# A change to a kernel

A Trainium2 kernel in raw Bass. Each change is traced through the code before it is run; then its result is given, and at the end why.

## The inputs

The reference program's inputs, by name, type and shape:

~~~text
x: float32 [8, 128, 128]
ctx_768: float32 [8, 77, 96]
g_xattn: float32 [2]
g_ffn: float32 [2]
L0_xattn_Wq: float32 [128, 1024]
L0_xattn_Wk: float32 [96, 1024]
L0_xattn_Wv: float32 [96, 1024]
L0_xattn_Wout: float32 [1024, 128]
L0_xattn_bout: float32 [128]
L0_ffn_Wr: float32 [128, 8]
L0_ffn_W1: float32 [8, 128, 512]
L0_ffn_W3: float32 [8, 128, 512]
L0_ffn_W2: float32 [8, 512, 128]
L1_xattn_Wq: float32 [128, 1024]
L1_xattn_Wk: float32 [96, 1024]
L1_xattn_Wv: float32 [96, 1024]
L1_xattn_Wo: float32 [1024, 128]
L1_xattn_bo: float32 [128]
L1_ffn_w_router: float32 [128, 8]
L1_ffn_w_gating: float32 [128, 8]
L1_ffn_w_gate: float32 [8, 128, 512]
L1_ffn_w_up: float32 [8, 128, 512]
L1_ffn_w_down: float32 [8, 512, 128]
~~~

## The kernel

This version passes the check below. Parts that the changes do not touch are left out, as marked.

~~~python
from contextlib import ExitStack
import numpy as np
import concourse.bass as bass
from concourse import mybir
F32 = mybir.dt.float32
F32R = mybir.dt.float32r
BF16 = mybir.dt.bfloat16
U32 = mybir.dt.uint32
ALU = mybir.AluOpType
ACT = mybir.ActivationFunctionType
AX = mybir.AxisListType
P = 128
D = 128
C = 96
B, S, M = 8, 128, 77
T = B * S
TT = T // P
KEYS = B * M
KT = -(-KEYS // P)
KLAST = KEYS - (KT - 1) * P
H0, DH0 = 8, 128
H1, DH1 = 16, 64
E, F = 8, 512
FT = F // P
TOPK = 2
CAP = max(1, -(-T * TOPK * 5 // (4 * E)))
SLOTS = E * CAP
EPS = 1e-5
BANK = 512
SCALE0 = 1.5 * DH0 ** -0.5
SCALE1 = DH1 ** -0.5
def f32(ap):
    return ap.bitcast(F32)
class Split:
    def __init__(self, hi, lo):
        self.hi, self.lo = hi, lo
    def __getitem__(self, at):
        return Split(self.hi[at], self.lo[at])
    def view(self, pattern, **sizes):
        return Split(self.hi.rearrange(pattern, **sizes), self.lo.rearrange(pattern, **sizes))
def matmul3(pe, out, lhsT, rhs, start=True, stop=True):
    pe.matmul(out, lhsT.hi, rhs.hi, start=start, stop=False)
    pe.matmul(out, lhsT.hi, rhs.lo, start=False, stop=False)
    return pe.matmul(out, lhsT.lo, rhs.hi, start=False, stop=stop)
# ... lines 45 to 49 left out
    def sb(self, name, shape, dt=F32):
        return self.stack.enter_context(self.nc.sbuf_tensor("sb_" + name, shape, dt))
    def split(self, name, shape):
        return Split(self.sb(name + "_hi", shape, F32R)[:], self.sb(name + "_lo", shape, F32R)[:])
    def sem(self, name):
        self.sems.append(self.stack.enter_context(self.nc.semaphore(name)))
        return self.sems[-1]
def wait(eng, sem, value):
    if not (isinstance(value, int) and value <= 0):
        eng.wait_ge(sem, value)
class Steps:
    def __init__(self, sem):
        self.sem, self.n = sem, 0
# ... lines 63 to 79 left out
def layernorm_stats(dve, step, x, stats, moments, tiles=range(TT)):
    for t in tiles:
        last = dve.bn_stats(stats[:, t, :], x[:, t, :])
    step(last)
    for t in tiles:
        last = dve.bn_aggr(moments[:, t, :], stats[:, t, :])
    step(last)
def layernorm_variance(dve, moments, variance_eps):
    return dve.tensor_scalar(variance_eps[:], moments[:, :, 1], EPS, None, ALU.add)
def layernorm_apply(dve, x, moments, rstd, xn, done):
    for t in range(TT):
        dve.tensor_scalar(xn[:, t, :], x[:, t, :], moments[:, t, 0:1], rstd[:, t:t + 1],
                          ALU.subtract, ALU.mult).then_inc(done, 1)
def prepare0(core, g, io):
    nc = core.nc
    with ExitStack() as stack:
# ... lines 96 to 101 left out
        wqT, wkT, wvT = (c.split(n, [P, H0, w]) for n, w in (("wq0T", D), ("wk0T", C), ("wv0T", C)))
# ... lines 103 to 105 left out
        xn = c.sb("xn_first", [P, TT, D])
        stats, moments = g.stats, g.moments
        var_eps = c.sb("ln_var0", [P, TT])
        rstd = c.sb("ln_rstd0", [P, TT])
# ... lines 110 to 114 left out
        var_done, rstd_done, xn_done = c.sem("a_var"), c.sem("a_rstd"), c.sem("a_xn")
        pe_done, hi_done, lo_done = c.sem("a_pe"), c.sem("a_hi"), c.sem("a_lo")
        wout_hi, wout_lo = c.sem("a_wouthi"), c.sem("a_woutlo")
        WQ, WK, CTX, QK, WV = range(5)
        KEY = [5, 6, 7, 8, 11, 12, 13, 14]
        VO, XN = 9, 10
        V0 = 15
        JOBS = V0 + KT
        WARM = {WQ: 14, QK: 8, KEY[0]: 4}
        def slot(j):
            return g.psum[:, 2 * (j % 4):2 * (j % 4) + 2, :].rearrange("p b n -> p (b n)")
        def evacuation(j):
# ... lines 127 to 143 left out
            rows = P if kt < KT - 1 else KLAST
# ... lines 145 to 162 left out
        def _(act):
# ... lines 164 to 168 left out
            for j in range(JOBS):
# ... lines 170 to 172 left out
                ps, to, factor = evacuation(j)
# ... lines 174 to 193 left out
        def _(dve):
            step = Chain(dve, g.dve_steps)
            dve.memset(warm[:], 0.0).then_inc(warm_done, 1)
            for j in range(JOBS):
# ... lines 198 to 204 left out
                ps, to, factor = evacuation(j)
# ... lines 206 to 212 left out
        def _(pe):
            pe.wait_ge(warm_done, 1)
            for j in range(JOBS):
# ... lines 216 to 221 left out
                if j == CTX:
                    pe.wait_ge(loaded["ctx"], 32)
                    for kt in range(KT):
                        rows = P if kt < KT - 1 else KLAST
                        last = pe.transpose(ps[0:C, kt * P:kt * P + rows], ctx_rows[0:rows, kt, :],
                                            g.ident[0:rows, 0:rows])
                elif j in (WQ, WK, WV):
                    name, w, rows = {WQ: ("wq", wq, D), WK: ("wk", wk, C), WV: ("wv", wv, C)}[j]
# ... lines 230 to 253 left out
                else:
                    pe.wait_ge(lo_done, VO + 1)
                    kt = j - V0
                    rows = P if kt < KT - 1 else KLAST
# ... lines 258 to 262 left out
PAIR = 2
# ... lines 264 to 270 left out
        last = dve.bn_aggr(g.moments[:, t, :], g.stats[:, t, :])
# ... lines 272 to 276 left out
def route_power(pool, g, p):
    r = g.route
    pool.wait_ge(r.var_done, p + 1)
    pool.tensor_tensor(r.rstd[:, tiles_of(p)], r.var[:, tiles_of(p)], g.minus_half[:, tiles_of(p)],
                       ALU.pow).then_inc(r.rstd_done, 1)
# ... lines 282 to 290 left out
        last = pe.transpose(r.turned_ps[:, i * P:(i + 1) * P], r.xn[:, p * PAIR + i, :], g.ident[:])
# ... lines 292 to 301 left out
        last = pe.matmul(r.logits_ps[:, i, :], r.xnT[:, i * P:(i + 1) * P], r.wr[:], start=True, stop=True)
# ... lines 303 to 311 left out
        last = dve.max(r.top[:, t, :], r.logits[:, t, :])
# ... lines 313 to 317 left out
        last = dve.max_index(r.index[:, t, :], r.top[:, t, :], r.logits[:, t, :])
# ... lines 319 to 323 left out
def route_choose(dve, g, p):
    r = g.route
    at = tiles_of(p)
    dve.wait_ge(r.expert_done, p + 1)
    for k in range(TOPK):
        last = dve.tensor_tensor(r.chosen[:, k, at, :], r.lane[:],
                                 r.expert[:, at, k:k + 1].to_broadcast([P, PAIR, E]), ALU.is_equal)
    last.then_inc(r.chosen_done, 1)
def route_counted(eng, g, p):
    r = g.route
    at = tiles_of(p)
# ... lines 335 to 360 left out
        last = dve.tensor_tensor(r.places[:, k], r.pos_ps(p), r.chosen[:, k, tiles_of(p), :], ALU.mult)
# ... lines 362 to 366 left out
def route_over(dve, own, g, p):
    r = g.route
    at = tiles_of(p)
# ... lines 370 to 372 left out
def route_address(eng, own, g, p):
    r = g.route
    at = tiles_of(p)
# ... lines 376 to 384 left out
def route_scatter(pool, g, t, k):
    r = g.route
    pool.wait_ge(r.at_done, t // PAIR + 1)
    pool.indirect_dma_start(
        out=g.expert_in, out_offset=bass.IndirectOffsetOnAxis(ap=r.scatter_at[:, k, t:t + 1], axis=0),
        in_=r.xn[:, t, :], in_offset=None, bounds_check=SLOTS - 1,
        oob_is_err=False).then_inc(r.scattered, 16)
def alloc_routing(core, g):
# ... lines 393 to 396 left out
    r.xn, r.xnT = core.sb("xn0", [P, TT, D]), core.sb("xn0T", [D, PAIR * P])
    r.var, r.rstd = core.sb("ln_var1", [P, TT]), core.sb("ln_rstd1", [P, TT])
# ... lines 399 to 402 left out
    r.index, r.expert = core.sb("top_index", [P, TT, 8], U32), core.sb("top_expert", [P, TT, TOPK])
# ... lines 404 to 407 left out
        core.sb(n, [P, TOPK, TT]) for n in ("pos", "over", "slot_base", "where_to"))
# ... lines 409 to 417 left out
    r.back_ps, r.turned_ps = bank[:, 0:PAIR * D], bank[:, PAIR * D:PAIR * D + PAIR * P]
    r.logits_ps = bank[:, 0:PAIR * E].rearrange("p (t e) -> p t e", e=E)
    def pos_ps(p):
        at = g.psum[:, 0, :] if p == TT // PAIR - 2 else bank
        return at[:, PAIR * E:2 * PAIR * E].rearrange("p (t e) -> p t e", e=E)
    r.pos_ps = pos_ps
def attention0(core, g, io):
    nc = core.nc
    with ExitStack() as stack:
# ... lines 427 to 432 left out
        pad_done, r = c.sem("b_pad"), g.route
        scores_done, max_done, exp_done = c.sem("b_scores"), c.sem("b_max"), c.sem("b_exp")
        recip_done, norm_done = c.sem("b_recip"), c.sem("b_norm")
        turned, hi_done, lo_done = c.sem("b_turned"), c.sem("b_hi"), c.sem("b_lo")
# ... lines 437 to 456 left out
            return turn - 1 if 0 < turn < TURNS else None
        def late(turn):
            return turn - 2 if turn > 1 else None
        block = stack.enter_context(nc.Block())
# ... lines 461 to 466 stand in the diff
                    sp.dma_start(g.weights1[j][i][0:rows, :], io[name][:, i * F:(i + 1) * F]
                                 ).then_inc(g.weights1_loaded[j], 16)
        @block.gpsimd
        def _(pool):
# ... lines 471 to 483 left out
            def step(turn, s):
                if exists(turn, s - 2):
# ... lines 486 to 488 left out
                    pool.tensor_tensor(w, w, rden[:, u % 4:u % 4 + 1].to_broadcast([P, KEYS]),
                                       ALU.mult).then_inc(norm_done, 1)
                if turn == 0 and s == 3:
                    own(pool.tensor_scalar(r.gated_bias[:], g.bias0[:], g.gates[:, 0:1], None, ALU.mult))
                if turn == 0 and s in (5, 7, 9, 11):
                    at = tiles_of((s - 5) // 2)
                    own.need()
                    pool.tensor_tensor(g.x[:, at, :], g.x[:, at, :],
                                       r.gated_bias[:].unsqueeze(1).to_broadcast([P, PAIR, D]),
                                       ALU.add).then_inc(r.biased, 1)
# ... lines 499 to 529 left out
        def _(pe):
            def values_product(turn, u, a, b):
                h = (u // 2) % H0
                for kt in range(a, b):
                    rows = P if kt < KT - 1 else KLAST
# ... lines 535 to 611 left out
        def _(dve):
            own = Own(dve, g.dve_steps)
            def step(turn, s):
# ... lines 615 to 619 left out
                if exists(turn, s - 2):
                    u = s - 2
                    for i, (a, b) in enumerate(CHUNKS):
                        dve.wait_ge(hi_done, unit(turn, u) * 2 + i + 1)
                        dve.tensor_tensor(weightsT[(u // 2) % 2].lo[:, a:b, u % 2, :],
                                          turned_bank(i)[:, 0:(b - a) * P].rearrange("p (k q) -> p k q", q=P),
                                          f32(weightsT[(u // 2) % 2].hi[:, a:b, u % 2, :]),
                                          ALU.subtract).then_inc(lo_done, 1)
# ... lines 628 to 631 left out
                if s == 5 and exists(turn, s - 6):
                    at = tiles_of(turn - 1)
                    dve.wait_ge(back_done, turn)
                    dve.wait_ge(r.biased, turn)
                    dve.scalar_tensor_tensor(out=g.x[:, at, :], in0=back_ps.rearrange("p (t d) -> p t d", d=D),
                                             scalar=g.gates[:, 0:1], in1=g.x[:, at, :],
                                             op0=ALU.mult, op1=ALU.add).then_inc(r.x_done, 1)
# ... lines 639 to 677 left out
def load_expert(sp, io, names, e, raw, loaded, which=(0, 1, 2)):
# ... lines 679 to 687 left out
SLOT_TILES = [(0, 112), (112, 216), (216, CAP)]
NSLOT = len(SLOT_TILES)
CREDIT = 16
FIRST_SLOTS, LIKE_SLOTS = SLOT_TILES[0][1], SLOT_TILES[1][1] - SLOT_TILES[1][0]
def move_slots(queue, dram, e, tile, sem, to_dram):
    for src, dst in ((dram[bass.ds(e * CAP, FIRST_SLOTS), :], tile[0:FIRST_SLOTS, 0, :]),
                     (dram[bass.ds(e * CAP + FIRST_SLOTS, 2 * LIKE_SLOTS), :].rearrange("(s p) d -> p s d", s=2),
                      tile[0:LIKE_SLOTS, 1:NSLOT, :])):
        if to_dram:
# ... lines 697 to 704 stand in the diff
    cuts = [first] + [b * M for b in range(1, B) if first < b * M < end] + [end]
    return [(a // M, a % M, z - a, a - first) for a, z in zip(cuts, cuts[1:])]
def values_stored_by(n):
    return 16 * sum(len(value_segments(m)) for m in range(n % VALUE_RING, n + 1, VALUE_RING))
def value_rows(n):
    return P if n // 2 < KT - 1 else KLAST
def value_product(pe, g, n, ps):
    kt, odd = n // 2, n % 2
    for i in range(2):
        first = odd * (H1 // 2) + 4 * i
        last = matmul3(pe, ps[0:value_rows(n), i, :], g.ctxT[:, kt * P:kt * P + value_rows(n)],
                       g.vo1[:, first:first + 4, :].view("p h d -> p (h d)"))
    return last
def value_copy(act, g, n, ps):
    if n >= VALUE_RING:
        act.wait_ge(g.values_stored[n % VALUE_RING], values_stored_by(n - VALUE_RING))
    return act.copy(g.staged_values[n % VALUE_RING][0:value_rows(n)].rearrange("p h d -> p (h d)"),
                    ps[0:value_rows(n)].rearrange("p b n -> p (b n)"))
def store_values(sp, g, n):
    for b, k, rows, at in value_segments(n):
        sp.dma_start(g.values1[b].rearrange("(h o k) d -> o k h d", o=2, k=M)[n % 2, k:k + rows],
                     g.staged_values[n % VALUE_RING][at:at + rows]).then_inc(g.values_stored[n % VALUE_RING], 16)
def wait_values(sp, g, b):
    end = ((b + 1) * M - 1) // P * 2 + 2
    for n in range(max(0, end - VALUE_RING), end):
        sp.wait_ge(g.values_stored[n % VALUE_RING], values_stored_by(n))
def dispatch(core, g, io):
# ... lines 732 to 769 stand in the diff
            sp.wait_ge(r.scattered, 16 * TT * TOPK)
            for i in range(2):
# ... lines 772 to 810 stand in the diff
            def evacuate(j):
                ps, to, factor = evacuation(j)
                dve.wait_ge(hi_done, j + 1)
                if factor == 1.0:
                    dve.tensor_tensor(to.lo, ps, f32(to.hi), ALU.subtract).then_inc(lo_done, 1)
                else:
                    for o in range(2):
                        last = dve.scalar_tensor_tensor(out=to.lo[:, o], in0=ps[:, o], scalar=factor,
                                                        in1=f32(to.hi[:, o]), op0=ALU.mult, op1=ALU.subtract)
                    last.then_inc(lo_done, 1)
            for t in range(last_pair * PAIR, TT):
# ... lines 822 to 845 stand in the diff
            step(dve.tensor_copy(g.gather_at[:], where_from[:]))
            dve.wait_ge(second_done, 1)
            step(dve.tensor_scalar(total[:], second[:], 1.0, 1e-12, ALU.add, ALU.add))
            step(dve.reciprocal(g.token_weights[:, 0, :], total[:]))
            step(dve.tensor_tensor(g.token_weights[:, 1, :], second[:], g.token_weights[:, 0, :], ALU.mult))
            step(dve.tensor_scalar(r.over[:], r.over[:], -1.0 / (1 << 16), 1.0, ALU.mult, ALU.add))
            step(dve.tensor_tensor(g.token_weights[:], g.token_weights[:], r.over[:], ALU.mult))
# ... lines 853 to 898 stand in the diff
        c = core.scope(stack)
        TILES, NT, FIRST, LIKE = SLOT_TILES, NSLOT, FIRST_SLOTS, LIKE_SLOTS
        parts = [[c.split(f"ews{i}_{n}", [P, F]) for n in range(3)] for i in range(2)]
        tokensT = [c.split(f"etokT{i}", [D, CAP]) for i in range(2)]
        silu = [c.sb(f"esilu{i}", [P, CAP]) for i in range(2)]
# ... lines 904 to 910 stand in the diff
        stored = g.experts_stored
        turned, turned_hi, turned_lo = c.sem("d_turned"), c.sem("d_turnedhi"), c.sem("d_turnedlo")
        up_done, silu_done, mult_done = c.sem("d_up"), c.sem("d_silu"), c.sem("d_mult")
        hid_hi, hid_lo = c.sem("d_hidhi"), c.sem("d_hidlo")
        down_done, result_done = c.sem("d_down"), c.sem("d_result")
        down_copied, back_done = c.sem("d_downout"), c.sem("d_back")
        def turns(step, engine):
            for i in range(2):
                step(0, i)
            with engine.Fori(1, E // 2 - 1) as turn:
                for i in range(2):
                    step(turn, i)
            step(E // 2 - 1, 0)
            step(E // 2 - 1, 1, ahead=False)
# ... lines 925 to 928 left out
        turned_ps = g.psum[:, 4, 0:CAP]
        back_ps = g.psum[:, 7, 0:NT * D].rearrange("p (s d) -> p s d", d=D)
        def before(turn, i):
            return isinstance(turn, int) and turn * 2 + i < 0
# ... lines 933 to 951 stand in the diff
                i = i % 2
                return pool.tensor_tensor(parts[i][n].lo, raw[i][n][:], f32(parts[i][n].hi), ALU.subtract)
            def up_low(turn, i, n):
                e = turn * 2 + i
# ... lines 956 to 958 left out
            def step(turn, i, ahead=True):
                e = turn * 2 + i
                if ahead:
                    for n in range(2):
                        up_low(turn, i + 1, n)
                wait(pool, down_done, e - 1)
                pool.wait_ge(down_w_hi, e + 1)
                low(i, 2).then_inc(down_w_lo, 1)
# ... lines 967 to 970 left out
        def _(act):
            def split_weight(turn, i, n):
# ... lines 973 to 979 left out
                act.copy(parts[i % 2][n].hi, raw[i % 2][n][:]).then_inc(down_w_hi if n == 2 else up_w_hi, 1)
            def tokens_hi(turn, i):
                act.wait_ge(turned, turn * 2 + i + 1)
                act.copy(tokensT[i % 2].hi, turned_ps).then_inc(turned_hi, 1)
            def hidden_high(turn, i, f):
# ... lines 985 to 990 left out
                act.copy(hid[i % 2].hi[:, f, :], hidden[f % 2][:]).then_inc(hid_hi, 1)
# ... lines 992 to 1025 left out
        def _(dve):
# ... lines 1027 to 1049 left out
            def step(turn, i, ahead=True):
                e = turn * 2 + i
                for f in range(FT):
                    n = e * FT + f
                    if f == 0:
                        copy_down(turn, i - 2)
                        hidden_low(turn, i - 1, FT - 1)
                    if f == 2:
                        copy_result(turn, i - 2)
                    dve.wait_ge(silu_done, n + 1)
                    wait(dve, hid_lo, n - 1)
                    dve.tensor_tensor(hidden[f % 2][:], silu[f % 2][:], up_bank(f, 1), ALU.mult).then_inc(mult_done, 1)
                    if f == 2 and ahead:
                        tokens_lo(turn, i + 1)
                    if f > 0:
                        hidden_low(turn, i, f - 1)
# ... lines 1066 to 1070 left out
            dve.tensor_tensor(parts[0][1].lo, raw[0][1][:], f32(parts[0][1].hi), ALU.subtract).then_inc(up_w_lo, 1)
# ... lines 1072 to 1078 left out
        def _(pe):
            def transposes(turn, i):
# ... lines 1081 to 1086 left out
                last.then_inc(turned, 1)
# ... lines 1088 to 1108 left out
            def step(turn, i, ahead=True):
                e = turn * 2 + i
                pe.wait_ge(up_w_lo, e * 2 + 2)
                pe.wait_ge(turned_lo, e + 1)
                for f in range(FT):
                    n = e * FT + f
                    wait(pe, mult_done, n - 1)
                    for which in range(2):
                        last = matmul3(pe, up_bank(f, which), parts[i][which][:, f * P:(f + 1) * P], tokensT[i])
                    last.then_inc(up_done, 1)
                    down(turn, i - 1, f)
                    if f == 0 and ahead:
                        transposes(turn, i + 1)
                    if f == 1:
                        back(turn, i - 2)
            pe.sem_inc(result_done, 1)
            transposes(0, 0)
            turns(step, pe)
            for f in range(FT):
                down(E // 2, -1, f)
            for i in range(2):
                back(E // 2, i - 2)
def combine(core, g, io):
    nc = core.nc
# ... lines 1133 to 1155 stand in the diff
            return slice(d * T // 2, (d + 1) * T // 2)
# ... lines 1157 to 1162 stand in the diff
                pool.wait_ge(g.experts_stored[i], CREDIT + 32 * (E // 2))
            for t in range(TT):
                for k in range(TOPK):
                    pool.indirect_dma_start(
# ... lines 1167 to 1174 stand in the diff
                pool.tensor_tensor(g.x[:, t, :], g.x[:, t, :], gated_bias[:], ALU.add)
# ... lines 1176 to 1195 stand in the diff
                act.copy(g.xn1T.hi[:, half(d)], turned_ps(d)).then_inc(x_hi, 1)
        @block.vector
# ... lines 1198 to 1211 stand in the diff
                                                  scalar=g.token_weights[:, k, t:t + 1], in1=g.x[:, t, :],
# ... lines 1213 to 1249 stand in the diff
def load_values(sp, g, b, i):
    rows = g.values1.rearrange("b n d -> (b n) d")[bass.ds(b * N1, N1), :]
    sp.dma_start(g.raw_values[i][:, 0:NT1 - 1, :],
                 rows[0:(NT1 - 1) * P, :].rearrange("(t p) d -> p t d", p=P)).then_inc(g.values_loaded[i], 16)
    sp.dma_start(g.raw_values[i][0:LAST1, NT1 - 1, :], rows[(NT1 - 1) * P:N1, :]).then_inc(g.values_loaded[i], 16)
def attention1(core, g, io):
    nc = core.nc
    with ExitStack() as stack:
        c = core.scope(stack)
        NT, LAST = NT1, LAST1
# ... lines 1260 to 1270 left out
        v_hi, v_lo = c.sem("e_vhi"), c.sem("e_vlo")
        scores_done, max_done, sub_done, exp_done = (c.sem("e_" + n) for n in ("scores", "max", "sub", "exp"))
        den_done, rden_done, norm_done = c.sem("e_den"), c.sem("e_rden"), c.sem("e_norm")
        turned, hi_done, lo_done = c.sem("e_turned"), c.sem("e_hi"), c.sem("e_lo")
# ... lines 1275 to 1292 left out
        def turns(step, engine):
            for turn in range(B // 2 + 1):
                for i in range(2):
                    step(turn, i, turn < B // 2, turn > 0)
# ... lines 1297 to 1303 left out
            def step(turn, i, new, old):
                if new and old:
                    b = turn * 2 + i
                    wait_values(sp, g, b)
                    sp.wait_ge(v_lo, b - 1)
                    load_values(sp, g, b, i)
# ... lines 1310 to 1313 left out
        def _(pool):
            for i in range(2):
                pool.memset(weights[i][:, N1:NT * P], 0.0).then_inc(pad_done, 1)
            def step(turn, i, new, old):
                if not middle(turn, i, new):
                    return
                b = turn * 2 + i - 1
                j = buffer_before(i)
                pool.wait_ge(rden_done, b + 1)
                pool.tensor_tensor(by_head[j], by_head[j], rden[:].unsqueeze(2).to_broadcast([P, H1, M]),
                                   ALU.mult).then_inc(norm_done, 1)
                pool.wait_ge(v_hi, b + 1)
                pool.tensor_tensor(value_low(j), raw_values[j][:], f32(value_high(j)), ALU.subtract).then_inc(v_lo, 1)
# ... lines 1327 to 1352 left out
        def _(dve):
            def normalise(b, i):
                dve.wait_ge(exp_done, b * 2 + 2)
                dve.tensor_reduce(paired(den), shifted(i % 2), AX.X, ALU.add).then_inc(den_done, 1)
                dve.wait_ge(den_done, b + 1)
                wait(dve, norm_done, b)
                dve.reciprocal(rden[:], den[:]).then_inc(rden_done, 1)
            def step(turn, i, new, old):
# ... lines 1361 to 1381 left out
                if old:
                    dve.wait_ge(pv_done, b)
                    rows = g.x[:, b - 2, :]
# ... lines 1385 to 1391 left out
        def _(pe):
            def step(turn, i, new, old):
# ... lines 1394 to 1410 left out
                if old:
                    pe.wait_ge(v_lo, b - 1)
                    wait(pe, x_done, b - 1)
                    for p, (a, z) in enumerate(CHUNKS):
                        pe.wait_ge(lo_done, (b - 2) * NC + p + 1)
                        for t in range(a, z):
                            rows = P if t < NT - 1 else LAST
# ... lines 1418 to 1426 left out
def experts1(core, g, io, out):
    nc = core.nc
    with ExitStack() as stack:
        c = core.scope(stack)
        HALF = T // 2
        HT = TT // 2
# ... lines 1433 to 1473 left out
        xn, stats, moments = c.sb("xn2", [P, TT, D]), g.stats, g.moments
        var_eps, rstd = c.sb("ln_var3", [P, TT]), c.sb("ln_rstd3", [P, TT])
        r_loaded, var_done, rstd_done, r_hi, r_lo = (c.sem("f_" + n) for n in ("rld", "var", "rstd", "rhi", "rlo"))
        xn_done, turned, x_hi, x_lo = (c.sem("f_" + n) for n in ("xn", "turned", "xhi", "xlo"))
        def turned_ps(d):
            return g.psum[:, d, :]
        def turns(step, engine):
            for i in range(2):
                step(0, i)
            with engine.Fori(1, E // 2 - 1) as turn:
                for i in range(2):
                    step(turn, i)
            for i in range(2):
                step(E // 2 - 1, i)
            step(E // 2, 0, drain=True)
        def first(turn, i):
            return isinstance(turn, int) and turn == 0 and i == 0
        def ahead(turn, i):
# ... lines 1492 to 1498 left out
            def step(turn, i, drain=False):
                if drain:
                    return
                e = turn * 2 + i
                if isinstance(turn, int) and turn == 0:
                    if i == 0:
                        sp.wait_ge(mixT_done, 1)
                        sp.dma_start(g.mix.rearrange("e (t p) -> (e t) p", p=P), mixT[:]).then_inc(mix_stored, 16)
                        sp.wait_ge(mix_stored, 16)
                    load_spread(e, i)
                    return
                sp.wait_ge(up_w_lo, e - 1)
                sp.wait_ge(down_w_lo, e - 1)
                load_expert(sp, io, LAYER1_EXPERTS, e, raw[i], w_loaded[i])
                sp.wait_ge(mixed_done, (e - 1) * 2)
                load_spread(e, i)
# ... lines 1515 to 1600 left out
        def _(dve):
# ... lines 1602 to 1669 left out
            for n in range(4):
                dve.wait_ge(back_done, n + 1)
                wait(dve, x_done, n - 1)
                rows = g.x[:, n % 2 * HT:(n % 2 + 1) * HT, :]
# ... lines 1674 to 1676 left out
        def _(pe):
            def step(turn, i, drain=False):
# ... lines 1679 to 1681 left out
                for u in range(UNITS):
# ... lines 1683 to 1696 left out
                    if first(turn, i) and u == 4:
                        pe.wait_ge(mix_done, 1)
                        pe.transpose(mixT_ps, mix[:].rearrange("p e t -> p (e t)"), g.ident[:]).then_inc(mix_turned, 1)
# ... lines 1700 to 1710 left out
            for t in range(TT):
                pe.wait_ge(xn_done, t + 1)
                last = pe.transpose(turned_ps(t // HT)[:, t % HT * P:(t % HT + 1) * P], xn[:, t, :], g.ident[:])
                if t % HT == HT - 1:
                    last.then_inc(turned, 1)
# ... lines 1716 to 1721 left out
            for d in range(2):
                pe.wait_ge(sum_done, (E - 2) * 2 + d + 1)
                for t in range(HT):
                    at = d * HALF + t * P
# ... lines 1726 to 1732 left out
def alloc(core, nc):
# ... lines 1734 to 1736 left out
    g.psum = core.stack.enter_context(nc.psum_tensor("ps_all", [P, 8, BANK], F32))
    g.x = core.sb("x", [P, TT, D])
    g.stats, g.moments = core.sb("ln_stats", [P, TT, 6]), core.sb("ln_moments", [P, TT, 2])
    g.ident = core.sb("ident", [P, P])
    g.zeros = core.sb("zeros", [P, 4 * D])
    g.minus_half = core.sb("minus_half", [P, TT])
# ... lines 1743 to 1746 left out
    flat = [w for pair in g.expert_w for w in pair]
    g.weights1 = [flat[0:2], flat[2:4], flat[4:6]]
    g.weights1_loaded = [core.sem(f"ld_weights1_{j}") for j in range(3)]
# ... lines 1750 to 1754 left out
    g.gather_at = core.sb("gather_at", [P, TOPK, TT], U32)
    g.token_weights = core.sb("token_weights", [P, TOPK, TT])
    g.ctxT = core.split("ctxT", [C, KEYS])
    g.expert_in = nc.dram_tensor("expert_in", [SLOTS, D], F32, kind="Internal").ap()
    g.expert_out = nc.dram_tensor("expert_out", [SLOTS, D], F32, kind="Internal").ap()
    g.values1 = nc.dram_tensor("values1", [B, H1 * M, D], F32, kind="Internal").ap()
    g.mix = nc.dram_tensor("mix", [E, T], F32, kind="Internal").ap()
# ... lines 1762 to 1769 stand in the diff
    io = dict(io)
    io["x"] = io["x"].rearrange("b s d -> (b s) d")
    io["ctx"] = io["ctx_768"].rearrange("b m c -> (b m) c")
    with ExitStack() as stack:
        core = Core(nc, stack)
# ... lines 1775 to 1782 left out
        with ExitStack() as layer1:
            c1 = core.scope(layer1)
            g.folds = c1.sb("folds", [P, 4 * H1 * D], F32R)
            part = [g.folds[0:C, i * H1 * D:(i + 1) * H1 * D] for i in range(4)]
# ... lines 1787 to 1792 stand in the diff
            g.raw_values = [c1.sb(f"vraw{i}", [P, NT1, D]) for i in range(2)]
            g.keys1 = c1.split("keys1", [D, B, H1, M])
            combine(core, g, io)
            attention1(core, g, io)
        experts1(core, g, io, out.rearrange("b s d -> (b s) d"))
_INS = ["x", "ctx_768", "g_xattn", "g_ffn",
        "L0_xattn_Wq", "L0_xattn_Wk", "L0_xattn_Wv", "L0_xattn_Wout", "L0_xattn_bout",
        "L0_ffn_Wr", "L0_ffn_W1", "L0_ffn_W3", "L0_ffn_W2",
        "L1_xattn_Wq", "L1_xattn_Wk", "L1_xattn_Wv", "L1_xattn_Wo", "L1_xattn_bo",
# ... lines 1802 to 1806 left out
    arrays, io = {}, {}
# ... lines 1808 to 1810 left out
        io[name] = nc.dram_tensor(f"in_{name}_dram", a.shape, mybir.dt.from_np(a.dtype), kind="ExternalInput").ap()
# ... lines 1812 to 1815 left out
~~~

## The check

Each version is built for the chip and then run in the instruction-level simulator with its race detector on. The run must end, and the outputs must be finite and agree with the reference within bounds. A version can fail by a data race, a semaphore race, a deadlock, NaN or inf, wrong values, a read of memory that it has not written, or a refusal by the build. The simulator fills memory that was never written with NaN and refuses most reads of bytes that still belong to an earlier tile.

## Change 1, to the kernel above

~~~diff
--- before.py
+++ after.py
@@ -461,6 +461,7 @@
         @block.sync
         def _(sp):
             sp.dma_start(r.wr[:], io["L0_ffn_Wr"]).then_inc(r.wr_loaded, 16)
+            sp.dma_start(g.wo1[:], io["L1_xattn_Wo"].rearrange("(t p) d -> p t d", p=P)).then_inc(g.wo1_loaded, 16)
             for j, name in enumerate(("L1_xattn_Wq", "L1_xattn_Wk", "L1_xattn_Wv")):
                 rows = io[name].shape[0]
                 for i in range(2):
@@ -697,8 +698,8 @@
             src, dst = dst, src
         queue.dma_start(dst, src).then_inc(sem, 16)
 VALUE_JOBS = 2 * KT
-EARLY_VALUES = 4
-VALUE_RING = 4
+EARLY_VALUES = 6
+VALUE_RING = 6
 def value_segments(n):
     first = n // 2 * P
     end = min(first + P, KEYS)
@@ -732,38 +733,43 @@
     nc = core.nc
     with ExitStack() as stack:
         c = core.scope(stack)
-        wo = c.sb("wo1", [P, H1 // 2, D])
+        wo = g.wo1
         wqT, wkT = c.split("wq1T", [P, H1 // 2, D]), c.split("wk1T", [P, H1 // 2, C])
         wvT, wo_s = c.split("wv1T", [P, H1 // 2, C]), c.split("wo1s", [P, H1 // 2, D])
         where_from = c.sb("where_from", [P, TOPK, TT])
         lead, second, total = c.sb("lead", [P, TT]), c.sb("second", [P, TT]), c.sb("total", [P, TT])
         r, last_pair = g.route, TT // PAIR - 1
-        wo_loaded, wo_hi, wo_lo = c.sem("c_ld_wo"), c.sem("c_wohi"), c.sem("c_wolo")
+        wo_hi, wo_lo = c.sem("c_wohi"), c.sem("c_wolo")
         lead_done, second_done = c.sem("c_lead"), c.sem("c_second")
         pe_done, hi_done, lo_done = c.sem("c_pe"), c.sem("c_hi"), c.sem("c_lo")
-        WQ, WK, WV, QK, QK_B, VO, VO_B = range(7)
-        VALUES = 7
-        JOBS = VALUES + EARLY_VALUES
+        WV, WQ, WK, VO, VO_B, QK = range(6)
+        VALUES = 6
+        QK_B = VALUES + EARLY_VALUES
+        JOBS = QK_B + 1
+        RAW = {WQ: (0, D), WK: (1, C), WV: (2, C)}
         RING = 3
         def slot(j):
             return g.psum[:, 2 * (j % RING):2 * (j % RING) + 2, :]
+        def is_value(j):
+            return VALUES <= j < QK_B
+        def lows(j):
+            return j + 1 if j < QK_B else VALUES + 1
         def evacuation(j):
             ps = slot(j)
             flat = ps.rearrange("p b n -> p (b n)").rearrange("p (h n) -> p h n", n=P)
             if j == WQ:
                 return flat, wqT, 1.0
             if j in (WK, WV):
-                return flat[:, :, 0:C], (wkT, wvT)[j - WK], 1.0
+                return flat[:, :, 0:C], (wkT if j == WK else wvT), 1.0
             if j in (QK, QK_B):
-                return ps[0:C].rearrange("p o (i d) -> p o i d", d=D), g.qk1[:, j - QK], SCALE1
+                return ps[0:C].rearrange("p o (i d) -> p o i d", d=D), g.qk1[:, int(j == QK_B)], SCALE1
             i = j - VO
             return ps[0:C].rearrange("p o (h d) -> p o h d", d=D), \
                 g.vo1.view("p (o h) d -> p o h d", o=2)[:, :, 4 * i:4 * i + 4, :], 1.0
         block = stack.enter_context(nc.Block())
         @block.sync
         def _(sp):
-            sp.dma_start(wo[:], io["L1_xattn_Wo"].rearrange("(t p) d -> p t d", p=P)).then_inc(wo_loaded, 16)
-            sp.wait_ge(pe_done, WV + 1)
+            sp.wait_ge(pe_done, WK + 1)
             for i in range(2):
                 load_expert(sp, io, LAYER0_EXPERTS, i, g.expert_w[i], g.expert_w_loaded[i], (0, 1))
                 load_expert(sp, io, LAYER0_EXPERTS, i, g.expert_w[i], g.expert_w2_loaded[i], (2,))
@@ -772,39 +778,32 @@
                 move_slots(sp, g.expert_in, i, g.expert_rows[i], g.expert_rows_loaded[i], False)
         @block.gpsimd
         def _(pool):
+            route_power(pool, g, last_pair)
             t = (last_pair - 1) * PAIR
             for k in range(TOPK):
                 route_scatter(pool, g, t - 1, k)
-            route_power(pool, g, last_pair)
-            for i in range(PAIR * TOPK):
-                route_scatter(pool, g, t + i // TOPK, i % TOPK)
-            pool.wait_ge(wo_loaded, 16)
-            pool.wait_ge(wo_hi, 1)
-            pool.tensor_tensor(wo_s.lo, wo[:], f32(wo_s.hi), ALU.subtract).then_inc(wo_lo, 1)
-            t = last_pair * PAIR
-            for i in range(PAIR * TOPK):
+            for i in range(2 * PAIR * TOPK):
                 route_scatter(pool, g, t + i // TOPK, i % TOPK)
             pool.wait_ge(r.scattered, 16 * TT * TOPK)
         @block.scalar
         def _(act):
             def evacuate(j):
                 act.wait_ge(pe_done, j + 1)
-                if j >= VALUES:
+                if is_value(j):
                     value_copy(act, g, j - VALUES, slot(j)).then_inc(hi_done, 1)
                     return
                 ps, to, factor = evacuation(j)
                 act.activation(to.hi, ps, ACT.Copy, scale=factor).then_inc(hi_done, 1)
-            for j in (WQ, WK, WV):
-                evacuate(j)
+            act.wait_ge(g.wo1_loaded, 16)
+            act.copy(wo_s.hi, wo[:]).then_inc(wo_hi, 1)
+            evacuate(WV)
+            evacuate(WQ)
             route_copy(act, g, last_pair)
-            act.wait_ge(wo_loaded, 16)
-            act.copy(wo_s.hi, wo[:]).then_inc(wo_hi, 1)
-            for j in (QK, QK_B, VO, VO_B):
+            for j in range(WK, QK_B):
                 evacuate(j)
             act.wait_ge(lead_done, 1)
             act.activation(second[:], lead[:], ACT.Exp).then_inc(second_done, 1)
-            for j in range(VALUES, JOBS):
-                evacuate(j)
+            evacuate(QK_B)
         @block.vector
         def _(dve):
             step, own = Chain(dve, g.dve_steps), Own(dve, g.dve_steps)
@@ -822,24 +821,25 @@
                 route_stats(dve, own, g, t)
             route_moments(dve, own, g, last_pair)
             route_variance(dve, own, g, last_pair)
-            evacuate(WQ)
+            dve.wait_ge(wo_hi, 1)
+            dve.tensor_tensor(wo_s.lo, wo[:], f32(wo_s.hi), ALU.subtract).then_inc(wo_lo, 1)
             for t in range(last_pair * PAIR, TT):
                 route_normalise(dve, g, t)
-            evacuate(WK)
             evacuate(WV)
+            evacuate(WQ)
             route_clip(dve, g, last_pair)
             route_top(dve, own, g, last_pair)
             route_index(dve, own, g, last_pair)
             route_expert(dve, g, last_pair)
             route_choose(dve, g, last_pair)
             route_counted(dve, g, last_pair)
-            evacuate(QK)
+            evacuate(WK)
             route_places(dve, g, last_pair)
             route_sum(dve, own, g, last_pair)
             route_over(dve, own, g, last_pair)
             route_address(dve, own, g, last_pair)
             dve.tensor_tensor(lead[:], r.top[:, :, 1], r.top[:, :, 0], ALU.subtract).then_inc(lead_done, 1)
-            for j in (QK_B, VO, VO_B):
+            for j in (VO, VO_B, QK, QK_B):
                 evacuate(j)
             step(dve.tensor_scalar(where_from[:], r.pos[:], float(CAP - 1), None, ALU.min))
             step(dve.tensor_tensor(where_from[:], where_from[:], r.base[:], ALU.add))
@@ -853,46 +853,45 @@
             step(dve.tensor_scalar(g.token_weights[:], g.token_weights[:], g.gates[:, 2:3], None, ALU.mult))
         @block.tensor
         def _(pe):
-            def job(j):
-                ps = slot(j)
-                if j >= VALUES + RING:
+            def free(j):
+                if is_value(j - RING):
                     pe.wait_ge(hi_done, j - RING + 1)
-                else:
-                    wait(pe, lo_done, j - RING + 1)
-                if j in (WQ, WK, WV):
-                    pe.wait_ge(g.weights1_loaded[j], 32)
-                    rows = (D, C, C)[j]
-                    flat = ps.rearrange("p b n -> p (b n)")
-                    for i in range(H1 // 2):
-                        w = g.weights1[j][i * P // F]
-                        at = i * P % F
-                        last = pe.transpose(flat[:, i * P:i * P + rows], w[0:rows, at:at + P],
-                                            g.ident[0:rows, 0:rows])
-                elif j < VALUES:
-                    if j >= VO:
-                        pe.wait_ge(lo_done, WV + 1)
-                        pe.wait_ge(wo_lo, 1)
-                    else:
-                        pe.wait_ge(lo_done, WK + 1)
-                    lhs, rhs = (wkT, wqT) if j < VO else (wvT, wo_s)
-                    part = j in (QK_B, VO_B)
-                    for i in range(H1 // 4):
-                        for odd in range(2):
-                            at, pair = slice(odd * DH1, (odd + 1) * DH1), part * (H1 // 4) + i
-                            last = matmul3(pe, ps[0:C, odd, i * D:(i + 1) * D], lhs[at, pair, :], rhs[at, pair, :])
-                else:
-                    pe.wait_ge(lo_done, VO_B + 1)
-                    last = value_product(pe, g, j - VALUES, ps)
+                elif j >= RING:
+                    pe.wait_ge(lo_done, lows(j - RING))
+            def turn_weights(j):
+                free(j)
+                n, rows = RAW[j]
+                pe.wait_ge(g.weights1_loaded[n], 32)
+                flat = slot(j).rearrange("p b n -> p (b n)")
+                for i in range(H1 // 2):
+                    at = i * P % F
+                    last = pe.transpose(flat[:, i * P:i * P + rows], g.weights1[n][i * P // F][0:rows, at:at + P],
+                                        g.ident[0:rows, 0:rows])
                 last.then_inc(pe_done, 1)
-            job(WQ)
-            job(WK)
-            job(WV)
+            def fold(j, lhs, rhs, part):
+                free(j)
+                for i in range(H1 // 4):
+                    for odd in range(2):
+                        at, pair = slice(odd * DH1, (odd + 1) * DH1), part * (H1 // 4) + i
+                        last = matmul3(pe, slot(j)[0:C, odd, i * D:(i + 1) * D], lhs[at, pair, :], rhs[at, pair, :])
+                last.then_inc(pe_done, 1)
+            turn_weights(WV)
+            turn_weights(WQ)
             route_turn(pe, g, last_pair)
+            turn_weights(WK)
             route_logits(pe, g, last_pair)
-            job(QK)
+            pe.wait_ge(lo_done, lows(WV))
+            pe.wait_ge(wo_lo, 1)
+            fold(VO, wvT, wo_s, 0)
             route_count(pe, g, last_pair)
-            for j in range(QK_B, JOBS):
-                job(j)
+            fold(VO_B, wvT, wo_s, 1)
+            pe.wait_ge(lo_done, lows(WK))
+            fold(QK, wkT, wqT, 0)
+            pe.wait_ge(lo_done, lows(VO_B))
+            for j in range(VALUES, QK_B):
+                free(j)
+                value_product(pe, g, j - VALUES, slot(j)).then_inc(pe_done, 1)
+            fold(QK_B, wkT, wqT, 1)
 def experts0(core, g, io):
     nc = core.nc
     with ExitStack() as stack:
@@ -904,7 +903,7 @@
         hidden = [c.sb(f"ehidden{i}", [P, CAP]) for i in range(2)]
         hid = [c.split(f"ehid{i}", [P, FT, CAP]) for i in range(2)]
         down_out = c.sb("edownT", [D, CAP])
-        result = [c.sb(f"eresult{i}", [P, NT, D]) for i in range(2)]
+        result = g.expert_results
         raw, w_loaded, w2_loaded = g.expert_w, g.expert_w_loaded, g.expert_w2_loaded
         rows, r_loaded = g.expert_rows, g.expert_rows_loaded
         up_w_hi, up_w_lo, down_w_hi, down_w_lo = (c.sem("d_" + n) for n in ("uwhi", "uwlo", "dwhi", "dwlo"))
@@ -933,19 +932,17 @@
         block = stack.enter_context(nc.Block())
         @block.sync
         def _(sp):
-            def step(turn, i, ahead=True):
-                e = turn * 2 + i
-                if isinstance(turn, int) and turn == 0:
-                    return
+            def load(e):
+                i = e % 2
                 sp.wait_ge(up_w_lo, e * 2 - 2)
                 load_expert(sp, io, LAYER0_EXPERTS, e, raw[i], w_loaded[i], (0, 1))
                 sp.wait_ge(turned, e - 1)
                 move_slots(sp, g.expert_in, e, rows[i], r_loaded[i], False)
                 sp.wait_ge(down_w_lo, e - 1)
                 load_expert(sp, io, LAYER0_EXPERTS, e, raw[i], w2_loaded[i], (2,))
-            for n in range(EARLY_VALUES):
-                store_values(sp, g, n)
-            turns(step, sp)
+            for e in range(2, E):
+                load(e)
+                store_values(sp, g, e - 2)
         @block.gpsimd
         def _(pool):
             def low(i, n):
@@ -1133,23 +1130,25 @@
     with ExitStack() as stack:
         c = core.scope(stack)
         gathered = c.sb("gathered", [P, TT, TOPK, D])
-        xn = c.sb("xn1", [P, TT, D])
+        xn = g.route.xn
         stats, moments = g.stats, g.moments
         var_eps, rstd = c.sb("ln_var2", [P, TT]), c.sb("ln_rstd2", [P, TT])
         gated_bias = c.sb("gated_bias", [P, D])
+        HT = TT // 2
         got = [c.sem(f"v_gathered{t}") for t in range(TT)]
         pe_done, hi_done, lo_done = c.sem("v_pe"), c.sem("v_hi"), c.sem("v_lo")
         var_done, rstd_done, bias_done, pad_done = (c.sem("v_" + n) for n in ("var", "rstd", "bias", "pad"))
         xn_done, turned, x_hi = c.sem("v_xn"), c.sem("v_turned"), c.sem("v_xhi")
-        VALUES = VALUE_JOBS - EARLY_VALUES
-        JOBS = VALUES + H1
+        KEY = [*range(8), *range(12, 20)]
+        VALUE = [*range(8, 12)]
+        JOBS = len(KEY) + len(VALUE)
         RING = 3
         half_keys = KEYS // 2
         def slot(j):
             return g.psum[:, 2 * (j % RING):2 * (j % RING) + 2, :]
-        def keys(j):
-            return slot(j)[:, :, 0:half_keys].rearrange("p n (b k) -> p n b k", k=M), \
-                g.keys1[:, :, j - VALUES, :].view("p (n b) k -> p n b k", n=2)
+        def keys(h):
+            return slot(KEY[h])[:, :, 0:half_keys].rearrange("p n (b k) -> p n b k", k=M), \
+                g.keys1[:, :, h, :].view("p (n b) k -> p n b k", n=2)
         def turned_ps(d):
             return g.psum[:, 6 + d, :]
         def half(d):
@@ -1157,6 +1156,10 @@
         block = stack.enter_context(nc.Block())
         @block.gpsimd
         def _(pool):
+            def power(d):
+                at = slice(d * HT, (d + 1) * HT)
+                pool.wait_ge(var_done, d + 1)
+                pool.tensor_tensor(rstd[:, at], var_eps[:, at], g.minus_half[:, at], ALU.pow).then_inc(rstd_done, 1)
             for i in range(2):
                 pool.memset(g.raw_values[i][:, NT1 - 1, :], 0.0).then_inc(pad_done, 1)
             for i in range(2):
@@ -1167,8 +1170,9 @@
                         out=gathered[:, t, k, :], out_offset=None, in_=g.expert_out,
                         in_offset=bass.IndirectOffsetOnAxis(ap=g.gather_at[:, k, t:t + 1], axis=0)
                     ).then_inc(got[t], 16)
-            pool.wait_ge(var_done, 1)
-            pool.tensor_tensor(rstd[:], var_eps[:], g.minus_half[:], ALU.pow).then_inc(rstd_done, 1)
+                if t == TT - 3:
+                    power(0)
+            power(1)
             pool.wait_ge(bias_done, 1)
             for t in range(TT):
                 pool.wait_ge(xn_done, t + 1)
@@ -1176,20 +1180,20 @@
         @block.sync
         def _(sp):
             sp.wait_ge(pad_done, 2)
+            for n, j in enumerate(VALUE):
+                sp.wait_ge(hi_done, j + 1)
+                store_values(sp, g, EARLY_VALUES + n)
             for b in range(2):
                 wait_values(sp, g, b)
                 load_values(sp, g, b, b)
-            for n in range(EARLY_VALUES, VALUE_JOBS):
-                sp.wait_ge(hi_done, n - EARLY_VALUES + 1)
-                store_values(sp, g, n)
         @block.scalar
         def _(act):
             for j in range(JOBS):
                 act.wait_ge(pe_done, j + 1)
-                if j < VALUES:
-                    value_copy(act, g, EARLY_VALUES + j, slot(j)).then_inc(hi_done, 1)
+                if j in VALUE:
+                    value_copy(act, g, EARLY_VALUES + VALUE.index(j), slot(j)).then_inc(hi_done, 1)
                 else:
-                    ps, to = keys(j)
+                    ps, to = keys(KEY.index(j))
                     act.copy(to.hi, ps).then_inc(hi_done, 1)
             for d in range(2):
                 act.wait_ge(turned, d + 1)
@@ -1198,14 +1202,22 @@
         def _(dve):
             step = Chain(dve, g.dve_steps)
             def keys_low(first, last):
-                for j in range(VALUES + first, VALUES + last):
-                    ps, to = keys(j)
-                    dve.wait_ge(hi_done, j + 1)
+                for h in range(first, last):
+                    ps, to = keys(h)
+                    dve.wait_ge(hi_done, KEY[h] + 1)
                     dve.tensor_tensor(to.lo, ps, f32(to.hi), ALU.subtract).then_inc(lo_done, 1)
+            def variance(d):
+                at = slice(d * HT, (d + 1) * HT)
+                dve.tensor_scalar(var_eps[:, at], moments[:, at, 1], EPS, None, ALU.add).then_inc(var_done, 1)
+            def normalise(d):
+                dve.wait_ge(rstd_done, d + 1)
+                for t in range(d * HT, (d + 1) * HT):
+                    dve.tensor_scalar(xn[:, t, :], g.x[:, t, :], moments[:, t, 0:1], rstd[:, t:t + 1],
+                                      ALU.subtract, ALU.mult).then_inc(xn_done, 1)
             dve.tensor_scalar(gated_bias[:], g.bias1[:], g.gates[:, 1:2], None, ALU.mult).then_inc(bias_done, 1)
-            AFTER = (0, 0, 0, 2, 4, 7, 10, 13)
+            KEYS_BY = (3, 5, 7, 8, 8, 9, 11, 13)
             for t in range(TT):
-                keys_low(AFTER[max(t - 1, 0)], AFTER[t])
+                keys_low(KEYS_BY[t - 1] if t else 0, KEYS_BY[t])
                 dve.wait_ge(got[t], 16 * TOPK)
                 for k in range(TOPK):
                     step(dve.scalar_tensor_tensor(out=g.x[:, t, :], in0=gathered[:, t, k, :],
@@ -1213,37 +1225,39 @@
                                                   op0=ALU.mult, op1=ALU.add))
                 step(dve.bn_stats(stats[:, t, :], g.x[:, t, :]))
                 last = dve.bn_aggr(moments[:, t, :], stats[:, t, :])
-            step(last)
-            layernorm_variance(dve, moments, var_eps).then_inc(var_done, 1)
-            keys_low(AFTER[-1], H1)
-            dve.wait_ge(rstd_done, 1)
-            layernorm_apply(dve, g.x, moments, rstd, xn, xn_done)
+                if t % HT == HT - 1:
+                    step(last)
+                    variance(t // HT)
+                if t == TT - 2:
+                    normalise(0)
+            keys_low(KEYS_BY[-1], H1)
+            normalise(1)
             for d in range(2):
                 dve.wait_ge(x_hi, d + 1)
                 dve.tensor_tensor(g.xn1T.lo[:, half(d)], turned_ps(d), f32(g.xn1T.hi[:, half(d)]), ALU.subtract)
         @block.tensor
         def _(pe):
+            def turn(d):
+                for t in range(d * HT, (d + 1) * HT):
+                    pe.wait_ge(xn_done, t + 1)
+                    last = pe.transpose(turned_ps(d)[:, t % HT * P:(t % HT + 1) * P], xn[:, t, :], g.ident[:])
+                last.then_inc(turned, 1)
             for j in range(JOBS):
                 ps = slot(j)
-                if j >= RING:
-                    if j - RING < VALUES:
-                        pe.wait_ge(hi_done, j - RING + 1)
-                    else:
-                        pe.wait_ge(lo_done, j - RING - VALUES + 1)
-                if j < VALUES:
-                    last = value_product(pe, g, EARLY_VALUES + j, ps)
+                if j - RING in KEY:
+                    pe.wait_ge(lo_done, KEY.index(j - RING) + 1)
+                elif j >= RING:
+                    pe.wait_ge(hi_done, j - RING + 1)
+                if j in VALUE:
+                    last = value_product(pe, g, EARLY_VALUES + VALUE.index(j), ps)
                 else:
-                    h = j - VALUES
+                    h = KEY.index(j)
                     for b in range(2):
                         last = matmul3(pe, ps[:, b, 0:half_keys], g.qk1[:, h // 8, h % 2, h % 8 // 2, :],
                                        g.ctxT[:, b * half_keys:(b + 1) * half_keys])
                 last.then_inc(pe_done, 1)
-            for t in range(TT):
-                pe.wait_ge(xn_done, t + 1)
-                d, at = t // (TT // 2), t % (TT // 2) * P
-                last = pe.transpose(turned_ps(d)[:, at:at + P], xn[:, t, :], g.ident[:])
-                if t % (TT // 2) == TT // 2 - 1:
-                    last.then_inc(turned, 1)
+            for d in range(2):
+                turn(d)
 N1 = H1 * M
 NT1 = -(-N1 // P)
 LAST1 = N1 - (NT1 - 1) * P
@@ -1762,8 +1776,9 @@
     g.experts_stored = [core.sem(f"experts_stored{i}") for i in range(2)]
     g.dve_steps = Steps(core.sem("dve_steps"))
     alloc_routing(core, g)
+    g.wo1, g.wo1_loaded = core.sb("wo1", [P, H1 // 2, D]), core.sem("ld_wo1")
     g.values_loaded = [core.sem(f"values_loaded{i}") for i in range(2)]
-    g.values_stored = [core.sem(f"values_stored{i}") for i in range(4)]
+    g.values_stored = [core.sem(f"values_stored{i}") for i in range(VALUE_RING)]
     g.expert_in_zeroed = core.sem("expert_in_zeroed")
     return g
 def flamingo(nc, io, out):
@@ -1787,6 +1802,7 @@
             g.qk1 = Split(part[0], part[1]).view("p (a o i d) -> p a o i d", a=2, o=2, d=D)
             g.vo1 = Split(part[2], part[3]).view("p (h d) -> p h d", d=D)
             g.staged_values = [c1.sb(f"vstage{i}", [P, H1 // 2, D]) for i in range(VALUE_RING)]
+            g.expert_results = [c1.sb(f"eresult{i}", [P, NSLOT, D]) for i in range(2)]
             dispatch(core, g, io)
             experts0(core, g, io)
             g.xn1T = c1.split("xn1T", [D, T])
~~~

### Trace

1. Hunks in order.
 - attention0 sync: one more DMA, `g.wo1`, with `g.wo1_loaded`.
 - `EARLY_VALUES` and `VALUE_RING` go from 4 to 6.
 - dispatch: jobs renumbered to WV, WQ, WK, VO, VO_B, QK = 0..5, values 6..11, `QK_B` = 12. Touches slots over banks 0..5, `pe_done`, `hi_done`, `lo_done`, `wo_hi`, `wo_lo`. The `wo_s.lo` subtraction moves from Pool to Vector, and Pool's `route_power` now comes before its first scatters.
 - experts0: `result` becomes `g.expert_results`. The sync loop is unrolled and a value store follows each load.
 - combine: `xn` becomes `g.route.xn`. 20 jobs, with values at 8..11 between keys. The layernorm is done in halves.
 - alloc: `wo1`, 6 `values_stored`; flamingo: 2 `eresult` tiles.

2. `wo1`. `H1 // 2` is 8, so `"(t p) d -> p t d"` over 1024 rows gives [128, 8, 128], which matches. The only writer is the new DMA (16). Scalar does `act.wait_ge(g.wo1_loaded, 16)` and then writes `wo_s.hi`. Does Vector read `wo` unordered with the DMA? It does `dve.wait_ge(wo_hi, 1)`, which follows the Scalar wait; closed. The operands are SBUF with an fp32 view of hi, legal on Vector. PE waits `wo_lo` 1 before `fold(VO, ...)`.

3. Dispatch slots, `free(j)`.
 - j=0,1,2: no wait.
 - j=3 waits lo 1, j=4 lo 2, j=5 lo 3, j=6 lo 4, j=7 lo 5, j=8 lo 6.
 - j=9 (`is_value(6)`) waits hi 7, j=10 hi 8, j=11 hi 9, and j=12 (`is_value(9)`) hi 10.
 Vector evacuates WV, WQ, WK, VO, VO_B, QK, QK_B, so `lo_done` goes 1..7 in that order and each threshold names the right slot. Scalar's order is 0, 1, 2..11, 12, so `hi_done` equals j+1. Each Vector read waits `hi_done`, j + 1, so the two readers of a bank are not on it together. The Trainium skill's PSUM page calls even read against read a collision, and this wait prevents it.

4. Are the fold operands ready? VO and VO_B need `wvT` (lo 1) and `wo_s` (`wo_lo`). QK needs `wqT` and `wkT`: `lows(WK)` is 3, which covers both. Values need `vo1` hi and lo of both halves: `lows(VO_B)` is 5. `QK_B` comes later on PE. `g.qk1[:, int(j == QK_B)]` picks part 0 for QK and part 1 for QK_B. `evacuation` maps VO and VO_B to i = 0, 1. `RAW` maps WQ, WK, WV to weights 0, 1, 2, each waited to 32. All agree.

5. Does a cycle form in dispatch?
 - Scalar: wo hi, WV, WQ, then `route_copy`, fed by PE `route_turn` after two transposes. That turn needs normalised tiles.
 - Vector normalises after `wo_hi` (Scalar's first act) and the pair's power. Pool now issues that power first, waiting only on variance, which Vector issues before it waits `wo_hi`.
 - Vector `evacuate(WV)` and `evacuate(WQ)` need hi 1 and 2, which Scalar gives before `route_copy`.
 - `route_clip` needs logits. PE reaches them after WK (`free(2)` waits for nothing), with the copy done.
 - `route_count` follows VO, which needs only lo 1 and `wo_lo`. Vector's `evacuate(WK)` needs hi 3, given after `route_copy`, and places follow the count.
 - Scalar's `lead_done` wait comes after job 11. Vector signals lead before evacuating VO, and waits `second_done` only after QK_B. Scalar does the Exp before QK_B.
 No cycle appears. The bodies of the routing helpers are partly left out and unchanged.

6. Pool scatters: t=3 with two k, then eight calls from t=4: 4,4,5,5,6,6,7,7. The old set was 3, 4, 5, then 6, 7, so none is lost. `r.scattered` is still waited to 256, which ends the DMA reads of `r.xn` before dispatch ends. Sync waits `pe_done` 3. PE's third job is WK, and the skill's TensorE page has matmuls completing in program order, so all raw weight reads are over before `expert_w` is overwritten.

7. Values. KT is 5, so there are 10 value jobs. Dispatch makes n=0..5 in six separate staged tiles, with no reuse wait needed. experts0 runs e=2..7 and stores `e - 2`, which is 0..5, complete. Do the loads keep their thresholds? `e * 2 - 2`, `e - 1` and `e - 1` are the same expressions for the same e, now Python ints, and a store waits for nothing, so sync cannot stall the experts there.

8. combine values. n=6..9 use ring slots 0..3. For n=6, `value_copy` waits `values_stored[0]` at `values_stored_by(0)`: segments of keys 0..127 cut at 77, two of them, so 32. Store 6 follows `hi_done` 9, hence follows that wait. Could the later `wait_values(0)` at 32 be met by store 6's increments instead of store 0's? The 32 had fully arrived before store 6 was issued, through Scalar's wait and `hi_done`; closed. The same argument holds for slots 1..3.

9. Batch coverage with the window of 6. b=0: end 2, n 0,1. b=1: end 4, n 0..3. b=3: keys 231..307, end 6, n 0..5. b=4: keys 308..384, end 8, n 2..7, needs 4..7. b=7: end 10, n 4..9. Each batch's tiles are inside its window. Stores 6..9 cover keys from 384 on, so they do not meet the loads of batches 0 and 1.

10. combine PSUM. Key jobs are 0..7 and 12..19. j=3 waits lo 1, j=8 lo 6, j=10 lo 8. j=11 has j-3=8, a value, so hi 9; j=14 hi 12. j=15 has KEY.index(12)=8, so lo 9, and j=19 lo 13. Vector's `keys_low` ranges are 0-3, 3-5, 5-7, 7-8, none, 8-9, 9-11, 11-13, then 13-16: all 16 heads once, in order. At t=5 head 8 waits `hi_done` 13. PE job 12 needs hi 10, which depends only on the stores from experts0. No loop.

11. Half layernorm. Pool stops after gathering t=5 for `var_done` 1. Vector gives it after t=3, whose gathers are already issued. Vector at t=6 waits `got[6]`, issued after `power(0)`, which is satisfiable, then normalises 0..3 on `rstd_done` 1. The second variance comes after t=7, and `power(1)` waits 2. Is an unfinished `bn_aggr` read? `step(last)` stands before each `variance(t // HT)`. Within a half the earlier aggregates precede later stepped Vector instructions, and the skill's VectorE page describes that queue as strict FIFO with a drain between ops. `normalise(0)` reads moments from that first half.

12. `g.x`. Pool's bias add waits `xn_done`, t + 1, after Vector has read that tile, and it starts only after `power(1)`. `g.route.xn` as output: its old readers (the scatters, and the PE turns) had ended by the end of dispatch. PE transposes wait `xn_done` and write banks 6 and 7, outside the ring. Scalar waits `turned` and Vector waits `x_hi`.

13. Lifetimes. Expert result stores may still be in flight while combine's Pool memsets `raw_values` and Scalar writes `keys1`. With `eresult` in the layer1 scope, neither can share its bytes. `staged_values` also outlives its stores.

14. Space. `wo1` adds 4096 B throughout, the ring adds 8192 B in layer1, the results keep 3072 B there, and combine drops 4096 B of `xn1`. attention1 grows by 15360 B. Its allocations are largely left out, so no total against the usable 208 KiB can be formed. This stays the one unresolved risk; no printed line shows an overflow.

15. Weighing. No race, cycle or wrong index was found. The riskiest new access is the refill of ring slots 0..3 beside the early stores, closed by `act.wait_ge(g.values_stored[n % VALUE_RING], values_stored_by(n - VALUE_RING))`. Next is Vector's read of `wo1`, closed by `dve.wait_ge(wo_hi, 1)`. The forecast is a pass, with space in attention1 as the residual doubt.

Verdict before the run: it passes the check (chance of passing: 82 in 100).

### Result

The version passed the check.

## Why change 1 passed

A near version failed with a data race:

~~~text
RaceCondition: Single-core race (core 0)
WRITE(sb_keys1_lo) without proper synchronization with prior op READ(sb_eresult0) that updates experts_stored0 to 144, but this WRITE only waited on experts_stored0 >= 112. The prior op is SDMA packets on HWDGE queue of Activation (qActDynamicHW) engines 0,1,2,3,4,5,6,7,8,9,10,11,12 (#16 on engine 0).
Prior Instruction I-4400 : ACT DMACopy out=[dt.float32@expert_out_set+260096:[[128, 104], [13312, 2], [1, 128]]] in=[dt.float32@sb_eresult0_set+128:[[384, 104], [128, 2], [1, 128]]] queue=qActDynamicHW mode=Copy oob_is_err=True cce_op=AluOpType.bypass single_packet=False ant_dge_precooked=True  update:S[experts_stored0]+=16
[cut]
~~~

From that version to this one:

~~~diff
--- before.py
+++ after.py
@@ -904,5 +904,5 @@
         hid = [c.split(f"ehid{i}", [P, FT, CAP]) for i in range(2)]
         down_out = c.sb("edownT", [D, CAP])
-        result = [c.sb(f"eresult{i}", [P, NT, D]) for i in range(2)]
+        result = g.expert_results
         raw, w_loaded, w2_loaded = g.expert_w, g.expert_w_loaded, g.expert_w2_loaded
         rows, r_loaded = g.expert_rows, g.expert_rows_loaded
@@ -1803,4 +1803,5 @@
             g.vo1 = Split(part[2], part[3]).view("p (h d) -> p h d", d=D)
             g.staged_values = [c1.sb(f"vstage{i}", [P, H1 // 2, D]) for i in range(VALUE_RING)]
+            g.expert_results = [c1.sb(f"eresult{i}", [P, NSLOT, D]) for i in range(2)]
             dispatch(core, g, io)
             experts0(core, g, io)
~~~

In combine, Vector now writes `g.keys1` low halves early: `KEYS_BY = (3, 5, 7, 8, 8, 9, 11, 13)` makes `keys_low` handle heads 0 to 2 before the first `dve.wait_ge(got[t], 16 * TOPK)`. Only Pool waits for the expert result stores, with `CREDIT + 32 * (E // 2)` = 144 on `g.experts_stored[i]`. `got` carried that wait on to Vector. In the kernel before the change `AFTER = (0, 0, 0, 2, 4, 7, 10, 13)` let no key low half be written before `got[2]`.

The near version's message names the pair. I-4400 reads `sb_eresult0` and raises `experts_stored0` to 144, while the write to `sb_keys1_lo` had waited only for 112. Its output offset 260096 is row 2032 = 6 * 320 + 112, so it is expert 6's second store, the last on that buffer. There `result` was allocated in experts0's own scope, and the message shows that `keys1_lo` met its bytes.

Here `result = g.expert_results`, allocated from `c1` with the layer. Those tiles stay live through combine, so `keys1` takes other bytes and no wait is needed. The rule, from the message, is that reused bytes need their last DMA read, here on the Activation queue, to be waited for before a compute instruction writes them. The Trainium skill's DMA page agrees that only the full semaphore count shows completion. The simulator pass settles nothing about the chip.

The trace in hindsight. The forecast was right. Step 13 decided it, naming the stores in flight, `keys1` and the layer scope. It named only Scalar as writer of `keys1`, while the message shows `keys1_lo`, which Vector writes. It also did not see that `KEYS_BY` puts that write ahead of `got[0]`, and step 15 ranked other accesses as riskiest.

Step 10 is false in "which depends only on the stores from experts0": `hi_done` 10 also needs PE job 9, which waits `lo_done` 7, reached at t=2 after `got[1]`. There is still no loop.

Step 11 leaned on "strict FIFO with a drain between ops", but the VectorE page warns that the drain does not make a same-engine read-after-write safe. The strict FIFO is also not on that page: the TensorE and PSUM pages state it. Steps 5 and 11 rested partly on helper bodies left out. The build settles the space doubt of step 14.

To carry over. When a change moves writes to a newly scoped tile ahead of the wait that used to precede them, check whether a DMA from the previous scope may still be reading those bytes, and whether that source tile now outlives the scope or the writer waits for the DMA's full count.
